# A change to a kernel

A Trainium2 kernel in raw Bass. Each change is traced through the code before it is run; then its result is given, and at the end why.

## The inputs

From the reference program:

~~~python
kernel_name = 'mk_vit_tower_cls_d2_tok_img1024_r4_108501'
~~~

The reference program's inputs, by name, type and shape:

~~~text
x: float32 [8, 1, 512, 256]
cls_tok: float32 [1, 1, 256]
L0_tok_w_qkv: float32 [768, 256]
L0_tok_b_qkv: float32 [768]
L0_tok_w_out: float32 [256, 256]
L0_tok_b_out: float32 [256]
L0_attn_W_alpha_w: float32 [256, 256]
L0_attn_W_alpha_b: float32 [256]
L0_attn_W_B_w: float32 [256, 256]
L0_attn_W_B_b: float32 [256]
L0_attn_W_C_w: float32 [256, 256]
L0_attn_W_C_b: float32 [256]
L0_attn_D_param: float32 [256]
L0_attn_ln_w: float32 [256]
L0_attn_ln_b: float32 [256]
L0_ffn_w1: float32 [1024, 256]
L0_ffn_conv_w: float32 [1024, 1, 3]
L0_ffn_conv_b: float32 [1024]
L0_ffn_w2: float32 [256, 1024]
L1_attn_W_in: float32 [1024, 256]
L1_attn_conv_w: float32 [512, 1, 4]
L1_attn_conv_b: float32 [512]
L1_attn_A_log: float32 [512, 16]
L1_attn_W_dt: float32 [512, 64]
L1_attn_b_dt: float32 [512]
L1_attn_W_B: float32 [16, 256]
L1_attn_W_C: float32 [16, 256]
L1_attn_W_out: float32 [256, 512]
L1_ffn_w_gate: float32 [1024, 256]
L1_ffn_w_up: float32 [1024, 256]
L1_ffn_w_down: float32 [256, 1024]
~~~

## The kernel

This version passes the check below. Parts that the changes do not touch are left out, as marked.

~~~python
from contextlib import ExitStack
import numpy as np
import concourse.bass as bass
from concourse import mybir
F32 = mybir.dt.float32
BF16 = mybir.dt.bfloat16
ALU = mybir.AluOpType
ACT = mybir.ActivationFunctionType
AX_X = mybir.AxisListType.X
RADD = bass.bass_isa.ReduceOp.add
B, S, D = 8, 512, 256
T = S + 1
P = 128
KT = D // P
H, HD = 16, 16
HG = 4
NG = H // HG
QT = S // P
HID = 1024
HT = HID // P
DI, NS, DTR = 512, 16, 64
DT = DI // P
PAIR = 2
# ... lines 24 to 29 left out
BANK = 512
ROWS_MAX = 6 * HD
KROWS = ROWS_MAX + 3
# ... lines 33 to 36 left out
for _name, _k in (("bq", 2), ("bk", 2), ("bo", 2), ("lnw", 2), ("lnb", 2), ("ba", 2), ("bB", 2), ("bC", 2),
                  ("Dp", 2), ("cls", 2), ("cw", 3 * HT), ("cb", HT), ("mw", 4 * DT), ("mb", DT), ("bdt", DT),
                  ("alog", DT * NS)):
# ... lines 40 to 46 stand in the diff
POOL_G = (0, 2, 3, 5, 6)
PE_CONV = (1, 2, 4, 7)
CONV_LAG = 3
# ... lines 50 to 52 left out
def tile_count(shared, p, c):
    mine = [k for k in range(HT) if (k in shared) == (c in shared)]
    return p * len(mine) + mine.index(c) + 1
Q_STEPS = (3, 3, 4, 5)
# ... lines 57 to 62 stand in the diff
        for p in range(PAIR):
            order.extend((n, p) for n in names)
    def ln(q):
# ... lines 66 to 80 left out
    for s in range(PAIR * HT + CONV_LAG):
        if s < PAIR * HT:
            order.append((f"f{s % HT}", s // HT))
        if s >= CONV_LAG and (s - CONV_LAG) % HT in PE_CONV:
            order.append((f"v{(s - CONV_LAG) % HT}c", (s - CONV_LAG) // HT))
# ... lines 86 to 95 stand in the diff
    ln(4)
    quantiser(2)
    each(*GU_ORDER)
# ... lines 99 to 101 left out
FILLS = {}
for _i, _f in enumerate(plan_fills()):
    if _f:
        FILLS[_f] = (_i % 4, sum(1 for _s, _ in FILLS.values() if _s == _i % 4))
# ... lines 106 to 112 left out
TAIL_DVE = 2
TAIL_ORDER = (2, 0, 3, 1)
def plan_units():
    u = []
    for s in range(STEPS):
        for t in range(QT):
            if s < HEADS:
                u.append(("S", s, t))
            if t == M_TILE and s % HG == 0 and 0 < s <= HEADS:
                u.append(("M", s // HG - 1))
        if s in (O_STEP, O_STEP + 1):
            u.append(("O", 0, s - O_STEP))
# ... lines 125 to 131 stand in the diff
        signals = []
        def signal(name):
            signals.append(ctx.enter_context(nc.semaphore(name)))
            return signals[-1]
        wq = sb("wq", [P, KT, D]); wk = sb("wk", [P, KT, D]); wv = sb("wv", [P, KT, D])
        bv = sb("bv", [P, D])
        wo = sb("wo", [P, NG, D])
        wa = sb("wa", [P, KT, D]); wB = sb("wB", [P, KT, D]); wC = sb("wC", [P, KT, D])
        w1 = sb("w1", [P, KT, HID], BF16); w2 = sb("w2", [P, HT, D], BF16)
# ... lines 141 to 153 stand in the diff
        ident = sb("ident", [P, P])
        mean_w = sb("mean_w", [P, P])
        eps = sb("eps", [P, 1]); eps_sq = sb("eps_sq", [P, 1])
        wsum = sb("wsum", [P, 8]); wtot = sb("wtot", [P, 8]); wscale = sb("wscale", [P, 8])
        winv = sb("winv", [P, 8])
        tok = sb("tok", [P, PAIR, 5, len(CHUNKS)])
        hres = sb("hres", [P, PAIR, KT, T])
        onorm = sb("onorm", [P, NG, S])
# ... lines 162 to 168 stand in the diff
        qkf = big[:, 0:PAIR * 4 * S].rearrange("p (b t q) -> p b t q", b=PAIR, t=4)
        mb = mid[:, 0:H * S].bitcast(BF16)
        q_stack = mb[:, 0:H * S].rearrange("p (h q) -> p h q", h=H)
# ... lines 172 to 177 left out
        W8 = HT * T + 8
# ... lines 179 to 186 left out
        def pad_columns(p):
            o = p * 2 * W8
# ... lines 189 to 202 stand in the diff
        def mid1(p, n):
            o = p * 4 * DT * T + n * T
            return mid[:, o:o + T]
        def mid4(p, n):
            o = p * 4 * DT * T + n * DT * T
            return mid[:, o:o + DT * T].rearrange("p (c t) -> p c t", c=DT)
# ... lines 209 to 213 left out
            return onorm[:, :, :].rearrange("p g q -> p (g q)")[:, o * P:(o + 1) * P]
        W4 = DT * S
# ... lines 216 to 227 stand in the diff
        def slot(name, p, rows=P):
            s, _ = FILLS[name, p]
            o = s * 2 * BANK + BANK - SPLIT
            return psum[0:rows, o:o + T]
# ... lines 232 to 241 left out
        def st_unit(v):
            o = (3 + 2 * (v % 2)) * BANK
# ... lines 244 to 253 stand in the diff
            ctx.enter_context(nc.semaphore(f"{n}_done")) for n in ("pe", "act", "dve", "pool"))
        weights_in = ctx.enter_context(nc.semaphore("weights_in"))
        raw_in = ctx.enter_context(nc.semaphore("raw_in"))
        setup_pool = ctx.enter_context(nc.semaphore("setup_pool"))
        setup_dve = ctx.enter_context(nc.semaphore("setup_dve"))
# ... lines 259 to 288 left out
        ln_normed = signal("ln_normed")
# ... lines 290 to 311 left out
        h_ready = signal("h_ready")
        m_tap0 = signal("m_tap0")
# ... lines 314 to 336 stand in the diff
        y_tail = signal("y_tail")
        scanned = signal("scanned")
        hc_ready = signal("hc_ready")
# ... lines 340 to 355 left out
        def col(name, k=0):
            return vec[:, VEC[name] + k:VEC[name] + k + 1]
        def q_of(q, p):
            return q * PAIR + p + 1
# ... lines 360 to 367 left out
        readers = {}
        for p in range(PAIR):
# ... lines 370 to 386 left out
            for c in range(HT):
                if c in PE_CONV:
                    readers[f"v{c}c", p] = (f_silu, HT * p + c + 1)
                readers[f"f{c}", p] = (f_copied if c in POOL_F else f_dve, tile_count(POOL_F, p, c))
                readers[f"G{c}", p] = (g_copied if c in POOL_G else g_dve, tile_count(POOL_G, p, c))
# ... lines 392 to 400 stand in the diff
            eng.wait_ge(full[s], n + 1)
        block = ctx.enter_context(nc.Block())
        @block.sync
        def _(sp):
            def load_x(turn):
                for p in range(PAIR):
                    sp.dma_start(xin[:, p], x[turn * PAIR + p].rearrange("k p q -> p k q")).then_inc(x_in[p], 16)
# ... lines 408 to 419 left out
            def turn(i, last):
                def stack_tile(t):
                    def rows(dst, slots, k, part):
# ... lines 423 to 453 left out
                for g in range(NGRP):
                    stack_max(g)
                    if 1 <= g <= NG:
                        if g == 1:
                            sp.wait_ge(parts_stored, 16)
# ... lines 459 to 464 stand in the diff
                for p in range(PAIR):
                    sp.wait_ge(h_ready, 2 * PAIR + 2 * p + 2)
                    sp.dma_start(out[i * PAIR + p].rearrange("k p t -> p k t"), hres[:, p]).then_inc(stored, 16)
                for done in (pe_done, act_done, dve_done, pool_done):
                    sp.wait_ge(done, i + 1)
                if not last:
                    sp.nop(nofuse=True)
                    sp.sem_clear(signal_range)
# ... lines 473 to 478 left out
        def _(pe):
# ... lines 480 to 482 left out
            with pe.Fori(0, TURNS) as i:
                pe.wait_ge(turn_start, i + 1)
                pe.nop(nofuse=True)
                def slot_free(name, p):
                    s, n = FILLS[name, p]
                    if n:
                        sig, k = readers[in_slot[s, n - 1]]
                        pe.wait_ge(sig, k)
                def fill(name, p, products, rows=P):
                    slot_free(name, p)
                    o = slot(name, p, rows)
                    for a, b in ((0, SPLIT), (SPLIT, T)):
                        for n, (lhs, rhs) in enumerate(products):
                            mm = nc.tensor.matmul(o[:, a:b], lhs, rhs[:, a:b], start=(n == 0),
                                                  stop=(n == len(products) - 1))
                    mm.then_inc(full[FILLS[name, p][0]], 1)
# ... lines 499 to 504 left out
                def convolve(p, c):
                    slot_free(f"v{c}c", p)
                    o, f = slot(f"v{c}c", p), padded(p, c)
                    for a, b in ((0, SPLIT), (SPLIT, T)):
                        for k in range(3):
                            mm = nc.tensor.matmul(o[:, a:b], tap(c, k), f[:, a + k:b + k], start=(k == 0), stop=(k == 2))
# ... lines 511 to 581 left out
                    nc.tensor.matmul(unit(("S", h, t)), q_stack[0:ROWS_MAX, h % H, t * P:(t + 1) * P],
                                                  k_stack[0:ROWS_MAX, h % H, :], start=True, stop=True).then_inc(
                                                      unit_full, 1)
# ... lines 585 to 665 left out
                for p in range(PAIR):
                    pe.wait_ge(q_ready, q_of(1, p))
                    for c in range(KT):
# ... lines 669 to 704 stand in the diff
                    if n == 0 and k:
                        pe.wait_ge(gated, k // NS)
                    for c in range(DT):
# ... lines 708 to 723 stand in the diff
                    fill(f"w{c}", p, [(wout[:, k, c * P:(c + 1) * P], mid4(p, 0)[:, k]) for k in range(DT)])
                project(0, 0)
                for n, c in enumerate(TAIL_ORDER):
                    if c < TAIL_DVE:
                        pe.wait_ge(tail_pool, c + 1)
                    else:
# ... lines 730 to 738 stand in the diff
                project(1, 1)
                layer_norm(4, lambda p: hres[:, p])
                token_maxima(2)
                token_rows(2)
                for p in range(PAIR):
                    pe.wait_ge(q_ready, q_of(2, p))
                    for name in GU_ORDER:
                        wt, c = (wg if name[0] == "G" else wu), int(name[1])
# ... lines 747 to 760 left out
        def _(act):
            def run(o, a, func, **kw):
                return nc.scalar.activation(o, a, func, **kw)
            def load_ln_exp():
                nc.scalar.preload_act_table_set("natural_log_exp_and_others")
# ... lines 766 to 769 left out
            with act.Fori(0, TURNS) as i:
# ... lines 771 to 805 left out
                for s in range(LAG_ST, STEPS + 2):
                    h = s - LAG_ST
                    r, k = divmod(s - LAG_PV - HG + 1, HG)
                    for u in range(2):
                        v = 2 * h + u
                        if h < HEADS:
# ... lines 812 to 816 left out
                            run(probs[:, h // HG % 2, h % HG, 2 * u:2 * u + 2], st_unit(v), ACT.Exp,
                                               scale=HD ** -0.5).then_inc(probs_ready, 1)
# ... lines 819 to 832 left out
                for p in range(PAIR):
                    act.wait_ge(ln_normed, q_of(0, p))
                    for c in range(KT):
                        run(mid2(p, 1)[:, c], mid2(p, 1)[:, c], ACT.Identity, bias=col("lnb", c),
                                      scale=col("lnw", c)).then_inc(affine, 1)
# ... lines 838 to 850 left out
                for s in range(PAIR * HT + 5):
# ... lines 852 to 856 left out
                    if 0 <= p < PAIR and c not in PE_CONV:
                        act.wait_ge(f_pool if c in POOL_F else f_dve, tile_count(POOL_F, p, c))
                        run(big8(p, 1)[:, c], big8(p, 0)[:, c], ACT.Identity, bias=col("cb", c),
                                     scale=col("cw", 3 * c + 1)).then_inc(f_mid, 1)
                    p, c = divmod(s - 5, HT)
                    if 0 <= p < PAIR and c in PE_CONV:
                        wait_full(act, f"v{c}c", p)
                        run(big8(p, 1)[:, c], slot(f"v{c}c", p), ACT.Silu, bias=col("cb", c)).then_inc(f_silu, 1)
                    elif 0 <= p < PAIR:
                        act.wait_ge(f_tap2, tile_count(PE_CONV, p, c))
                        run(big8(p, 1)[:, c], big8(p, 1)[:, c], ACT.Silu).then_inc(f_silu, 1)
# ... lines 868 to 932 stand in the diff
                for s in range(PAIR * HT + 2):
                    p, c = divmod(s, HT)
                    if s < PAIR * HT and c in POOL_G:
                        wait_full(act, f"G{c}", p)
                        run(big8(p, 0)[:, c], slot(f"G{c}", p), ACT.Copy).then_inc(g_copied, 1)
# ... lines 938 to 946 left out
        def _(dve):
            V = nc.vector
            def affine2(o, a, s1, s2, op0, op1=ALU.bypass):
                return V.tensor_scalar(o, a, s1, s2, op0, op1)
            def over_channels(row, tiles=KT):
                return row.unsqueeze(1).broadcast_to([P, tiles, T])
            V.memset(eps[:, :], EPS).then_inc(setup_dve, 1)
            V.memset(eps_sq[:, :], EPS * EPS).then_inc(setup_dve, 1)
            V.memset(mean_w[:, :], 1.0 / D).then_inc(setup_dve, 1)
            V.memset(wsum[:, :], 0.0).then_inc(setup_dve, 1)
# ... lines 957 to 963 stand in the diff
            dve.wait_ge(setup_dve, done)
            for n, raw in enumerate(raws):
                V.tensor_reduce(wsum[:, n:n + 1], raw, AX_X, ALU.add, apply_absolute_value=True).then_inc(setup_dve, 1)
                done += 1
            dve.wait_ge(setup_pool, SETUP_POOL + 1)
            affine2(wscale[:, :], wtot[:, :], 1.0 / (HID * D), 1e-5, ALU.mult, ALU.max).then_inc(setup_dve, 1)
            done += 1
            dve.wait_ge(setup_dve, done)
# ... lines 972 to 990 left out
            with dve.Fori(0, TURNS) as i:
# ... lines 992 to 1092 left out
                    V.tensor_reduce(negmax[:, h // HG % 2, k:k + 1], unit(("S", h, t)), AX_X, ALU.max,
                                    negate=True).then_inc(unit_free, 1)
# ... lines 1095 to 1153 left out
                for s in range(PAIR * HT + 4):
# ... lines 1155 to 1160 left out
                    if 0 <= p < PAIR and c not in PE_CONV:
                        hd, acc = big8(p, 0)[:, c], big8(p, 1)[:, c]
# ... lines 1163 to 1166 left out
                    if 0 <= p < PAIR and c not in PE_CONV:
                        hd, acc = big8(p, 0)[:, c], big8(p, 1)[:, c]
# ... lines 1169 to 1179 left out
                scales(1, 1)
                round_tiles(1, 0)
                scale_tiles(1, 1)
# ... lines 1183 to 1245 stand in the diff
                for p in range(PAIR):
                    V.tensor_tensor(bxc0[:, p], first[:, p, 0:NS], first[:, p, NS:2 * NS], ALU.mult).then_inc(
                        first_state, 1)
# ... lines 1249 to 1254 stand in the diff
                    V.tensor_tensor(b0[:, p], x0.unsqueeze(1).broadcast_to([P, NS, DT]),
                                    first[:, p, 0:NS].unsqueeze(2).broadcast_to([P, NS, DT]), ALU.mult).then_inc(
                                        first_state, 1)
                    V.scalar_tensor_tensor(out=mid4(p, 0)[:, :, 0], in0=x0, scalar=s0[:, p:p + 1],
                                           in1=mid4(p, 1)[:, :, 0], op0=ALU.mult, op1=ALU.mult).then_inc(first_state, 1)
# ... lines 1260 to 1312 left out
                dve.drain().then_inc(dve_done, 1)
        @block.gpsimd
# ... lines 1315 to 1328 stand in the diff
            with pool.Fori(0, TURNS) as i:
                pool.wait_ge(turn_start, i + 1)
                pool.nop(nofuse=True)
                G.memset(k_stack[ROWS_MAX:KROWS, :, :], 1.0).then_inc(pads, 1)
                pool.wait_ge(pads, 1)
                G.memset(vaug[:, :, :, :, HD:32].rearrange("p b k h e -> p (b k h) e"), 1.0).then_inc(pads, 1)
# ... lines 1335 to 1358 left out
                for p in range(PAIR):
                    pool.wait_ge(rows_copied, 2 * q_of(0, p))
                    for c in POOL_F:
                        pool.wait_ge(f_copied, tile_count(POOL_F, p, c))
                        G.tensor_tensor(big8(p, 0)[:, c], big8(p, 0)[:, c], mid1(p, 9), ALU.mult).then_inc(f_pool, 1)
                for p in range(PAIR):
                    pool.wait_ge(rows_copied, 2 * q_of(1, p) - 1)
                    G.tensor_tensor(
                        big8(p, 0)[:, DVE_TILES:], big8(p, 1)[:, DVE_TILES:],
                        mid1(p, 8).unsqueeze(1).broadcast_to([P, HT - DVE_TILES, T]), ALU.mult).then_inc(pool_scaled, 1)
                for p in range(PAIR):
# ... lines 1370 to 1387 stand in the diff
                spread_pool(0)
# ... lines 1389 to 1395 stand in the diff
                        hc_ready, 1)
# ... lines 1397 to 1403 stand in the diff
                    G.tensor_tensor(st(1, k)[:, c], st(0, k)[:, c], c_row(k), ALU.mult).then_inc(tail_pool, 1)
                for p in range(PAIR):
                    pool.wait_ge(rows_copied, 2 * q_of(2, p))
                    for c in POOL_G:
                        pool.wait_ge(g_copied, tile_count(POOL_G, p, c))
                        G.tensor_tensor(big8(p, 0)[:, c], big8(p, 0)[:, c], mid1(p, 9), ALU.mult).then_inc(g_pool, 1)
                for p in range(PAIR):
                    pool.wait_ge(rows_copied, 2 * q_of(3, p) - 1)
# ... lines 1412 to 1418 left out
def kernel(**inputs):
# ... lines 1420 to 1431 left out
    wB, wC = a["L1_attn_W_B"], a["L1_attn_W_C"]
# ... lines 1433 to 1445 left out
    ws = {
        "w1": a["L0_ffn_w1"].T, "w2": a["L0_ffn_w2"].T, "wg": a["L1_ffn_w_gate"].T, "wu": a["L1_ffn_w_up"].T,
        "wd": a["L1_ffn_w_down"].T,
        "wq": by_feature(qkv[:, 0]).T, "wk": by_feature(qkv[:, 1]).T, "wv": qkv[:, 2].reshape(D, D).T,
# ... lines 1450 to 1456 stand in the diff
    nc = _bacc.Bacc("TRN2", target_bir_lowering=False, num_devices=1)
    arrays = {"in_x": _np.ascontiguousarray(a["x"].reshape(B, S, KT, P).transpose(0, 2, 3, 1))}
    x = nc.dram_tensor("in_x", (B, KT, P, S), F32, kind="ExternalInput").ap()
    w = {}
    for name in _WEIGHTS:
# ... lines 1462 to 1469 stand in the diff
~~~

## The check

Each version is built for the chip and then run in the instruction-level simulator with its race detector on. The run must end, and the outputs must be finite and agree with the reference within bounds. A version can fail by a data race, a semaphore race, a deadlock, NaN or inf, wrong values, a read of memory that it has not written, or a refusal by the build. The simulator fills memory that was never written with NaN and refuses most reads of bytes that still belong to an earlier tile. The race detector takes semaphore waits and drains, with what follows from them, as order. Queue order serves between TensorE's matmuls and transposes, except in the row-tile case below; on another engine it does not order a compute instruction's write after an earlier compute instruction's read, whatever the distance. It also counts as data races, when nothing orders them, two engines on one PSUM bank and 32-partition quadrant, reads included; two matmuls from different row tiles of one tiling mode into one bank and quadrant; and two Pool instructions in which different Q7 cores both read or both write the same 16 partitions, the cores being counted from each operand's start partition. A wait on an engine's compute instruction covers its earlier compute instructions. Most reads of SBUF or PSUM bytes last written under another tensor's name are refused, padding included.

## Change 1, to the kernel above

~~~diff
--- before.py
+++ after.py
@@ -40,7 +40,7 @@
     VEC[_name] = _n
     _n += _k
 NVEC = _n
-SETUP_POOL = 6
+SETUP_POOL = 2
 SETUP_DVE = 6 + 5 + 2 + 15 + 1
 DVE_TILES = 5
 POOL_F = (1, 2, 4, 5, 7)
@@ -57,6 +57,11 @@
 QK_ORDER = ("q0", "k0", "q1", "k1")
 QK_PLACE = (0, 2, 1, 3)
 GU_ORDER = ["G0", "G1"] + [n for c in range(HT - 2) for n in (f"G{c + 2}", f"U{c}")] + [f"U{HT - 2}", f"U{HT - 1}"]
+MAMBA_FILLS = [(f"d{c}", 0) for c in range(DT)] + [("x0", 0), ("x1", 0)] + [(f"d{c}", 1) for c in range(DT)] \
+    + [("x2", 0), ("x3", 0), ("bc", 0), ("bc", 1), ("x0", 1), ("x1", 1), ("z0", 0), ("z1", 0), ("x2", 1), ("x3", 1),
+       ("z2", 0), ("z3", 0)]
+Z_STEPS = (3, 6, 9, 12)
+ROWS = 4
 def plan_fills():
     order = []
     def each(*names):
@@ -86,10 +91,9 @@
     quantiser(1)
     each("g0", "g1")
     ln(3)
-    each(*[f"d{c}" for c in range(DT)])
-    each("bc")
-    each(*[f"x{c}" for c in range(DT)])
-    each(*[f"z{c}" for c in range(DT)])
+    while len(order) % 4 != 2:
+        order.append(None)
+    order.extend(MAMBA_FILLS)
     while len(order) % 4 != 2:
         order.append(None)
     each("w0", "w1")
@@ -125,7 +129,7 @@
     u += [("O", 1, 0), ("O", 1, 1)]
     return u
 UNITS = {k: i for i, k in enumerate(plan_units())}
-def build(nc, x, w, scratch, out):
+def build(nc, x, w, scratch, bc_dram, out):
     with ExitStack() as ctx:
         def sb(name, shape, dt=F32):
             return ctx.enter_context(nc.sbuf_tensor(name, shape, dt))
@@ -141,13 +145,12 @@
         wg = sb("wg", [P, KT, HID], BF16); wu = sb("wu", [P, KT, HID], BF16); wd = sb("wd", [P, HT, D], BF16)
         wx = sb("wx", [P, KT, DI]); wz = sb("wz", [P, KT, DI])
         wdt = sb("wdt", [P, DI])
-        wbc = sb("wbc", [P, KT, 96])
+        wbc = sb("wbc", [P, KT, 2 * NS])
         wout = sb("wout", [P, DT, D])
         vec = sb("vec", [P, NVEC])
         aneg = sb("aneg", [P, DT * NS])
-        sel = sb("sel", [96, 32], BF16)
-        ones96 = sb("ones96", [96, P], BF16)
-        bc0 = sb("bc0", [96, PAIR, 32], BF16)
+        ones32 = sb("ones32", [2 * NS, P])
+        bc0 = sb("bc0", [2 * NS, PAIR, 2 * NS])
         first = sb("first", [P, PAIR, 32])
         b0 = sb("b0", [P, PAIR, NS, DT])
         bxc0 = sb("bxc0", [P, PAIR, NS]); s0 = sb("s0", [P, PAIR])
@@ -162,7 +165,6 @@
         osb = sb("osb", [P, S]); lsum = sb("lsum", [P, S])
         negmax = sb("negmax", [P, 2, HG * QT])
         nm_rows = sb("nm_rows", [HG * QT, 3, P], BF16)
-        bcp = sb("bcp", [96, PAIR, T + 1], BF16)
         big = sb("big", [P, 2 * (2 * HT * T + 16)])
         mid = sb("mid", [P, PAIR * 4 * DT * T])
         probs = big[:, 0:2 * HG * QT * S].rearrange("p (b j k q) -> p b j k q", b=2, j=HG, k=QT)
@@ -189,14 +191,16 @@
             return big[:, o:o + HT * (T + 1)].rearrange("p (c t) -> p c t", c=HT)[:, :, 0:1], \
                 big[:, o + HT * (T + 1):o + HT * (T + 1) + 1]
         def big_un(p):
-            o = p * 2 * W8
+            o = (0, 2 * W8 + DT * T)[p]
             return big[:, o:o + KT * T].rearrange("p (c t) -> p c t", c=KT)
         def big_sq(p):
-            o = p * 2 * W8 + KT * T
+            o = (KT * T, 2 * W8 + 2 * DT * T + KT * T)[p]
             return big[:, o:o + KT * T].rearrange("p (c t) -> p c t", c=KT)
         def big4(p, n):
-            o = p * 2 * W8 + 2 * KT * T + n * DT * T
+            o = (2 * KT * T + n * DT * T, 2 * W8 + n * (DT * T + KT * T))[p]
             return big[:, o:o + DT * T].rearrange("p (c t) -> p c t", c=DT)
+        def bc_rows(p):
+            return big_sq(p)[0:2 * NS, 0]
         def mid2(p, n):
             o = p * 4 * DT * T + n * KT * T
             return mid[:, o:o + KT * T].rearrange("p (c t) -> p c t", c=KT)
@@ -216,12 +220,13 @@
         def st(n, i):
             o = (0, 3)[n] * W4 + i % (3, 2)[n] * W4
             return big[:, o:o + W4].rearrange("p (c t) -> p c t", c=DT)
-        def c_row(i):
-            o = 5 * W4 + (i % 2) * S
+        def row(n):
+            o = big.shape[1] - 10 * S + n * S
             return big[:, o:o + S]
-        def b_row(i):
-            o = 5 * W4 + 2 * S + (i % 2) * S
-            return big[:, o:o + S]
+        def b_row(k):
+            return row((6, 7, 0, 1)[k % ROWS])
+        def c_row(k):
+            return row((8, 9, 2, 3)[k % ROWS])
         def b_dve(k):
             return DT - 1 - k % 2
         psum = ctx.enter_context(nc.psum_tensor("psum", [P, 8 * BANK], F32))
@@ -244,10 +249,9 @@
             return psum[:, o:o + 2 * BANK].rearrange("p (k q) -> p k q", k=2)
         pv_bank = psum[:, 7 * BANK:8 * BANK]
         y_psum = psum[:, 0:4 * BANK].rearrange("p (c t) -> p c t", c=DT)
-        c_psum = psum[:, 6 * BANK:7 * BANK]
-        b_psum = psum[:, 7 * BANK:8 * BANK]
+        z_psum = psum[:, 7 * BANK:8 * BANK]
         def a_psum(j):
-            o = (4 + j % 2) * BANK
+            o = (4 + j % 3) * BANK
             return psum[:, o:o + BANK]
         turn_start = ctx.enter_context(nc.semaphore("turn_start"))
         pe_done, act_done, dve_done, pool_done = (
@@ -314,23 +318,26 @@
         m_tap = signal("m_tap")
         m_silu = signal("m_silu")
         z_silu = signal("z_silu")
-        bc_split = signal("bc_split")
+        z_first = signal("z_first")
+        z_full = signal("z_full")
+        z_raw = signal("z_raw")
+        z_late = signal("z_late")
+        bc_copied = signal("bc_copied")
+        bc_stored = [signal(f"bc_stored{p}") for p in range(PAIR)]
+        b_in = [signal(f"b_in{n}") for n in range(ROWS)]
+        c_in = [signal(f"c_in{n}") for n in range(ROWS)]
         sp_pre = signal("sp_pre")
         sp_act = signal("sp_act")
         sp_round = signal("sp_round")
         sp_sum = signal("sp_sum")
         dt_ready = signal("dt_ready")
         dtx_ready = signal("dtx_ready")
-        b_spread = signal("b_spread")
-        c_spread = signal("c_spread")
         bc_first = signal("bc_first")
         first_full = signal("first_full")
         first_copied = signal("first_copied")
         first_state = signal("first_state")
         decay = signal("decay")
-        c_copied = signal("c_copied")
         b_used = signal("b_used")
-        b_copied = signal("b_copied")
         b_pool = signal("b_pool")
         tail_pool = signal("tail_pool")
         tail_dve = signal("tail_dve")
@@ -392,9 +399,9 @@
                 readers[f"U{c}", p] = (prod, HT * p + c + 1)
             for c in range(DT):
                 readers[f"x{c}", p] = (m_tap, 3 * (DT * p + c) + 3)
-                readers[f"z{c}", p] = (z_silu, DT * p + c + 1)
+                readers[f"z{c}", p] = (z_silu, c + 1)
                 readers[f"d{c}", p] = (sp_pre, DT * p + c + 1)
-            readers["bc", p] = (bc_split, 6 * p + 2)
+            readers["bc", p] = (bc_copied, p + 1)
         in_slot = {place: key for key, place in FILLS.items()}
         def wait_full(eng, name, p):
             s, n = FILLS[name, p]
@@ -459,6 +466,24 @@
                         sp.wait_ge(st_full, 2 * HG * g)
                         stack_quarter(g - 1, q_stack, Q_PARTS, 0)
                         stack_quarter(g - 1, k_stack, K_PARTS, 2)
+                for p in range(PAIR):
+                    sp.wait_ge(bc_copied, p + 1)
+                    sp.dma_start(bc_dram[p], bc_rows(p)).then_inc(bc_stored[p], 16)
+                for k in range(PAIR * NS):
+                    p, n = divmod(k, NS)
+                    if k == 0:
+                        sp.wait_ge(bc_stored[0], 16)
+                    if k == 2:
+                        sp.wait_ge(bc_stored[1], 16)
+                        sp.wait_ge(dt_ready, PAIR)
+                    if k >= ROWS:
+                        sp.wait_ge(b_used, k - ROWS + 1)
+                        sp.wait_ge(b_pool, k - ROWS + 1)
+                    sp.dma_start(b_row(k), bc_dram[p, n:n + 1, 1:T].broadcast_to([P, S])).then_inc(b_in[k % ROWS], 16)
+                    if k >= ROWS:
+                        sp.wait_ge(hc_ready, k - ROWS + 1)
+                    sp.dma_start(c_row(k), bc_dram[p, NS + n:NS + n + 1, 1:T].broadcast_to([P, S])).then_inc(
+                        c_in[k % ROWS], 16)
                 if not last:
                     sp.wait_ge(q_ready, 4 * PAIR)
                     load_x(i + 1)
@@ -669,36 +694,39 @@
                         fill(f"g{c}", p, [(w2[:, k, c * P:(c + 1) * P], mid_bf(p, 5, HT)[:, k]) for k in range(HT)])
                 layer_norm(3, lambda p: hres[:, p])
                 warm("d0", 0, WARM["LN3"])
-                for p in range(PAIR):
-                    pe.wait_ge(ln_normed, q_of(3, p))
-                    for c in range(DT):
-                        fill(f"d{c}", p, [(wdt[:, c * P:(c + 1) * P], big_un(p)[:, 0])])
-                for p in range(PAIR):
-                    fill("bc", p, [(wbc[:, k], big_un(p)[:, k]) for k in range(KT)], rows=96)
-                for p in range(PAIR):
-                    for c in range(DT):
-                        fill(f"x{c}", p, [(wx[:, k, c * P:(c + 1) * P], big_un(p)[:, k]) for k in range(KT)])
-                for p in range(PAIR):
-                    for c in range(DT):
-                        fill(f"z{c}", p, [(wz[:, k, c * P:(c + 1) * P], big_un(p)[:, k]) for k in range(KT)])
-                pe.wait_ge(z_silu, DT * PAIR)
-                pe.wait_ge(bc_split, 6 * PAIR)
-                pe.wait_ge(bc_first, 1)
-                nc.tensor.matmul(c_psum[:, 0:PAIR * 32], ones96[:, :], bc0[:, :, :].rearrange("p b r -> p (b r)"),
+                def mamba_input(name, p):
+                    kind, c = name[0], int(name[-1]) if name != "bc" else 0
+                    if kind == "d":
+                        fill(name, p, [(wdt[:, c * P:(c + 1) * P], big_un(p)[:, 0])])
+                    elif kind == "b":
+                        fill(name, p, [(wbc[:, k], big_un(p)[:, k]) for k in range(KT)], rows=2 * NS)
+                    else:
+                        wt = wx if kind == "x" else wz
+                        fill(name, p, [(wt[:, k, c * P:(c + 1) * P], big_un(p)[:, k]) for k in range(KT)])
+                for name, p in MAMBA_FILLS:
+                    if name == "d0":
+                        pe.wait_ge(ln_normed, q_of(3, p))
+                    mamba_input(name, p)
+                sig, n = readers[in_slot[3, FILLS["w1", 0][1] - 1]]
+                pe.wait_ge(sig, n)
+                for c in range(DT):
+                    for k in range(KT):
+                        nc.tensor.matmul(z_psum[:, 2 * PAIR * NS + c:2 * PAIR * NS + c + 1],
+                                         wz[:, k, c * P:(c + 1) * P], big_un(1)[:, k, 0:1],
+                                         start=(k == 0), stop=(k == KT - 1))
+                pe.wait_ge(bc_first, PAIR)
+                nc.tensor.matmul(z_psum[:, 0:2 * PAIR * NS], ones32[:, :], bc0[:, :, :].rearrange("p b r -> p (b r)"),
                                  start=True, stop=True).then_inc(first_full, 1)
-                def spread_row(k, r, o):
-                    return nc.tensor.matmul(o, sel[:, r:r + 1].broadcast_to([96, P]), bcp[:, k // NS, 1:T],
-                                            start=True, stop=True)
-                def spread_b(k):
-                    if k:
-                        pe.wait_ge(b_copied, k)
-                    spread_row(k, k % NS, b_psum).then_inc(b_spread, 1)
-                def spread_c(k):
-                    if k:
-                        pe.wait_ge(c_copied, k)
+                def late_z(c):
+                    if c:
+                        pe.wait_ge(z_raw, c)
                     else:
                         pe.wait_ge(first_copied, 1)
-                    spread_row(k, NS + k % NS, c_psum).then_inc(c_spread, 1)
+                        pe.wait_ge(z_first, 1)
+                    for k in range(KT):
+                        mm = nc.tensor.matmul(z_psum, wz[:, k, c * P:(c + 1) * P], big_un(1)[:, k, 1:T],
+                                              start=(k == 0), stop=(k == KT - 1))
+                    mm.then_inc(z_full, 1)
                 def add_y(k):
                     n = k % NS
                     pe.wait_ge(hc_ready, k + 1)
@@ -708,16 +736,11 @@
                         mm = nc.tensor.matmul(y_psum[:, c], ident[:, :], st(1, k)[:, c], start=(n == 0),
                                               stop=(n == NS - 1))
                     mm.then_inc(y_summed, 1)
-                spread_b(0)
-                spread_c(0)
-                spread_b(1)
                 for k in range(PAIR * NS):
-                    if k + 2 < PAIR * NS:
-                        spread_b(k + 2)
-                    if k + 1 < PAIR * NS:
-                        spread_c(k + 1)
                     if k:
                         add_y(k - 1)
+                    if k in Z_STEPS:
+                        late_z(Z_STEPS.index(k))
                 pe.wait_ge(gated, PAIR - 1)
                 pe.wait_ge(scanned, DT * NS * PAIR)
                 def project(p, c):
@@ -730,9 +753,7 @@
                         pe.wait_ge(tail_dve, c - TAIL_DVE + 1)
                     nc.tensor.matmul(y_psum[:, c], ident[:, :], st(1, PAIR * NS - 1)[:, c], start=False,
                                      stop=True).then_inc(y_tail, 1)
-                pe.wait_ge(c_copied, NS * PAIR)
-                pe.wait_ge(b_copied, NS * PAIR)
-                pe.wait_ge(tail_dve, DT - TAIL_DVE)
+                pe.wait_ge(z_raw, DT)
                 project(0, 1)
                 pe.wait_ge(gated, PAIR - 1 + DT)
                 project(1, 0)
@@ -868,65 +889,82 @@
                 copy_rows(1)
                 load_ln_exp()
                 layer_norm(3)
-                for p in range(PAIR):
-                    for c in range(DT):
-                        wait_full(act, f"d{c}", p)
-                        run(mid4(p, 2)[:, c], slot(f"d{c}", p), ACT.Identity, bias=col("bdt", c)).then_inc(sp_pre, 1)
+                def step_input(p, c):
+                    wait_full(act, f"d{c}", p)
+                    run(mid4(p, 2)[:, c], slot(f"d{c}", p), ACT.Identity, bias=col("bdt", c)).then_inc(sp_pre, 1)
+                def absolute(p):
                     act.wait_ge(sp_pre, DT * (p + 1))
                     run(mid4(p, 3), mid4(p, 2), ACT.Abs).then_inc(sp_act, 1)
+                def exponential(p):
+                    act.wait_ge(sp_act, 3 * p + 1)
+                    run(mid4(p, 3), mid4(p, 3), ACT.Exp, scale=-1.0).then_inc(sp_act, 1)
+                def logarithm(p):
+                    act.wait_ge(sp_act, 3 * p + 2)
+                    run(big4(p, 0), mid4(p, 3), ACT.Ln, bias=1.0).then_inc(sp_act, 1)
                 def first_tap(p, c):
                     wait_full(act, f"x{c}", p)
                     run(mid4(p, 0)[:, c], slot(f"x{c}", p), ACT.Identity, bias=col("mb", c),
                                   scale=col("mw", 4 * c + 3)).then_inc(m_tap0, 1)
-                for p in range(PAIR):
-                    act.wait_ge(sp_act, p + 1)
-                    run(mid4(p, 3), mid4(p, 3), ACT.Exp, scale=-1.0).then_inc(sp_act, 1)
-                for p in range(PAIR):
-                    first_tap(0, 2 * p)
-                    first_tap(0, 2 * p + 1)
-                    act.wait_ge(sp_act, PAIR + p + 1)
-                    run(big4(p, 0), mid4(p, 3), ACT.Ln, bias=1.0).then_inc(sp_act, 1)
+                def silu(p, c):
+                    act.wait_ge(m_tap, 3 * (DT * p + c) + 3)
+                    run(mid4(p, 0)[:, c], mid4(p, 0)[:, c], ACT.Silu).then_inc(m_silu, 1)
+                for c in range(DT):
+                    step_input(0, c)
+                absolute(0)
+                first_tap(0, 0)
+                first_tap(0, 1)
+                exponential(0)
+                for c in range(DT):
+                    step_input(1, c)
+                logarithm(0)
+                first_tap(0, 2)
+                absolute(1)
+                first_tap(0, 3)
+                exponential(1)
+                first_tap(1, 0)
+                logarithm(1)
                 nc.scalar.preload_act_table(ACT.Silu)
-                for c in range(DT):
-                    first_tap(1, c)
-                    act.wait_ge(m_tap, 3 * c + 3)
-                    run(mid4(0, 0)[:, c], mid4(0, 0)[:, c], ACT.Silu).then_inc(m_silu, 1)
-                for c in range(DT):
+                def silu_z(c):
                     wait_full(act, f"z{c}", 0)
                     run(mid4(0, 1)[:, c], slot(f"z{c}", 0), ACT.Silu).then_inc(z_silu, 1)
-                    act.wait_ge(m_tap, 3 * (DT + c) + 3)
-                    run(mid4(1, 0)[:, c], mid4(1, 0)[:, c], ACT.Silu).then_inc(m_silu, 1)
+                first_tap(1, 1)
+                silu(0, 0)
+                silu(0, 1)
+                silu_z(0)
+                silu_z(1)
+                first_tap(1, 2)
+                silu(0, 2)
+                silu(0, 3)
+                first_tap(1, 3)
+                silu_z(2)
+                silu_z(3)
                 for c in range(DT):
-                    wait_full(act, f"z{c}", 1)
-                    run(mid4(1, 1)[:, c], slot(f"z{c}", 1), ACT.Silu).then_inc(z_silu, 1)
+                    silu(1, c)
+                act.wait_ge(first_full, 1)
+                run(mid4(1, 1)[:, :, 0], z_psum[:, 2 * PAIR * NS:2 * PAIR * NS + DT], ACT.Silu).then_inc(z_first, 1)
                 load_ln_exp()
                 act.wait_ge(first_full, 1)
-                run(first[:, :, :].rearrange("p b r -> p (b r)"), c_psum[:, 0:PAIR * 32], ACT.Copy).then_inc(
+                run(first[:, :, :].rearrange("p b r -> p (b r)"), z_psum[:, 0:2 * PAIR * NS], ACT.Copy).then_inc(
                     first_copied, 1)
                 act.wait_ge(dt_ready, PAIR)
-                act.wait_ge(bc_split, 6 * PAIR)
-                def copy_b(k):
-                    if k >= 2:
-                        act.wait_ge(b_pool, k - 1)
-                    act.wait_ge(b_used, k + 1)
-                    run(b_row(k), b_psum, ACT.Copy).then_inc(b_copied, 1)
-                copy_b(0)
                 for p in range(PAIR):
                     for n in range(NS):
                         k = NS * p + n
                         for c in range(DT):
                             j = DT * k + c
-                            if j >= 2:
-                                act.wait_ge(scanned, j - 1)
+                            if j >= 3:
+                                act.wait_ge(scanned, j - 2)
                             run(a_psum(j), mid4(p, 2)[:, c, 1:T], ACT.Exp,
                                          scale=aneg[:, c * NS + n:c * NS + n + 1]).then_inc(decay, 1)
-                            if c == 1:
-                                if k >= 2:
-                                    act.wait_ge(hc_ready, k - 1)
-                                act.wait_ge(c_spread, k + 1)
-                                run(c_row(k), c_psum, ACT.Copy).then_inc(c_copied, 1)
-                                if k + 1 < PAIR * NS:
-                                    copy_b(k + 1)
+                            if c == 2 and k in Z_STEPS:
+                                zc = Z_STEPS.index(k)
+                                act.wait_ge(z_full, zc + 1)
+                                run(mid4(1, 1)[:, zc, 1:T], z_psum, ACT.Copy).then_inc(z_raw, 1)
+                nc.scalar.preload_act_table(ACT.Silu)
+                act.wait_ge(z_raw, DT)
+                for c in TAIL_ORDER:
+                    run(mid4(1, 1)[:, c, 1:T], mid4(1, 1)[:, c, 1:T], ACT.Silu).then_inc(z_late, 1)
+                load_ln_exp()
                 layer_norm(4)
                 nc.scalar.preload_act_table(ACT.Silu)
                 copy_rows(2)
@@ -957,7 +995,7 @@
             V.memset(tok[:, :, :, :], 1.0).then_inc(setup_dve, 1)
             dve.wait_ge(setup_pool, 1)
             dve.wait_ge(setup_pool, SETUP_POOL)
-            V.memset(ones96[:, :], 1.0).then_inc(setup_dve, 1)
+            V.memset(ones32[:, :], 1.0).then_inc(setup_dve, 1)
             dve.wait_ge(raw_in, 16 * len(raw_w))
             raws = [big[:, n * raw_n:(n + 1) * raw_n] for n in range(len(raw_w))]
             done = 6
@@ -1183,63 +1221,66 @@
                 round_tiles(1, 1)
                 add_ffn(0, "g")
                 layer_norm(3, lambda p: hres[:, p])
-                for p in range(PAIR):
-                    ps, dst = slot("bc", p, 96), bcp[:, p, 0:T]
-                    r1, r2 = big_sq(p)[0:96, 0], big_sq(p)[0:96, 1]
+                def round_up(p):
+                    dve.wait_ge(sp_act, 3 * p + 2)
+                    affine2(big4(p, 1), mid4(p, 3), 1.0, 1.0, ALU.add, ALU.subtract).then_inc(sp_round, 1)
+                def taps(p, c):
+                    k = DT * p + c
+                    dve.wait_ge(m_tap0, k + 1)
+                    xp, acc = slot(f"x{c}", p), mid4(p, 0)[:, c]
+                    for n in range(1, 4):
+                        if n > 1:
+                            dve.wait_ge(m_tap, 3 * k + n - 1)
+                        V.scalar_tensor_tensor(out=acc[:, n:T], in0=xp[:, 0:T - n], scalar=col("mw", 4 * c + 3 - n),
+                                               in1=acc[:, n:T], op0=ALU.mult, op1=ALU.add).then_inc(m_tap, 1)
+                def copy_bc(p):
                     wait_full(dve, "bc", p)
-                    V.tensor_copy(dst, ps).then_inc(bc_split, 1)
-                    dve.wait_ge(bc_split, 6 * p + 1)
-                    V.tensor_tensor(r1, ps, dst, ALU.subtract).then_inc(bc_split, 1)
-                    dve.wait_ge(bc_split, 6 * p + 2)
-                    V.tensor_copy(dst[32:64], r1[32:64]).then_inc(bc_split, 1)
-                    V.tensor_copy(dst[64:96], r1[64:96]).then_inc(bc_split, 1)
-                    dve.wait_ge(bc_split, 6 * p + 4)
-                    V.tensor_tensor(r2[64:96], r1[64:96], dst[64:96], ALU.subtract).then_inc(bc_split, 1)
-                    dve.wait_ge(bc_split, 6 * p + 5)
-                    V.tensor_copy(dst[64:96], r2[64:96]).then_inc(bc_split, 1)
-                dve.wait_ge(bc_split, 6 * PAIR)
-                V.tensor_tensor(bc0[:, :, :], sel[:, :].unsqueeze(1).broadcast_to([96, PAIR, 32]),
-                                bcp[:, :, 0:1].broadcast_to([96, PAIR, 32]), ALU.mult).then_inc(bc_first, 1)
-                for p in range(PAIR):
-                    dve.wait_ge(sp_act, PAIR + p + 1)
-                    affine2(big4(p, 1), mid4(p, 3), 1.0, 1.0, ALU.add, ALU.subtract).then_inc(sp_round, 1)
-                for p in range(PAIR):
-                    for c in range(DT):
-                        k = DT * p + c
-                        dve.wait_ge(m_tap0, k + 1)
-                        xp, acc = slot(f"x{c}", p), mid4(p, 0)[:, c]
-                        for n in range(1, 4):
-                            if n > 1:
-                                dve.wait_ge(m_tap, 3 * k + n - 1)
-                            V.scalar_tensor_tensor(out=acc[:, n:T], in0=xp[:, 0:T - n], scalar=col("mw", 4 * c + 3 - n),
-                                                            in1=acc[:, n:T], op0=ALU.mult, op1=ALU.add).then_inc(
-                                                                m_tap, 1)
-                for p in range(PAIR):
+                    V.tensor_copy(bc_rows(p), slot("bc", p, 2 * NS)).then_inc(bc_copied, 1)
+                    dve.wait_ge(bc_copied, p + 1)
+                    affine2(bc0[:, p], ident[0:2 * NS, 0:2 * NS], bc_rows(p)[:, 0:1], None, ALU.mult).then_inc(bc_first, 1)
+                def steps_of(p):
                     flat = mid4(p, 2).rearrange("p c t -> p (c t)")
                     dve.wait_ge(sp_sum, 2 * p + 2)
                     V.scalar_tensor_tensor(out=flat, in0=flat, scalar=0.0,
                                                        in1=big4(p, 1).rearrange("p c t -> p (c t)"),
                                                        op0=ALU.max, op1=ALU.add).then_inc(dt_ready, 1)
+                taps(0, 0)
+                taps(0, 1)
+                round_up(0)
+                taps(0, 2)
+                taps(0, 3)
+                for p in range(PAIR):
+                    copy_bc(p)
+                round_up(1)
+                taps(1, 0)
+                taps(1, 1)
+                steps_of(0)
+                taps(1, 2)
+                taps(1, 3)
+                steps_of(1)
                 dve.wait_ge(dt_ready, PAIR)
+                dve.wait_ge(m_silu, DT * PAIR)
+                V.tensor_tensor(mid4(1, 3), mid4(1, 2), mid4(1, 0), ALU.mult).then_inc(dtx_ready, 1)
                 def spread(k):
-                    dve.wait_ge(b_spread, k + 1)
+                    dve.wait_ge(b_in[k % ROWS], 16 * (k // ROWS + 1))
                     if k >= 3:
                         dve.wait_ge(hc_ready, k - 2)
                     m = b_dve(k)
                     V.tensor_tensor(st(0, k)[:, 0:m], mid4(k // NS, 3)[:, 0:m, 1:T],
-                                    b_psum.unsqueeze(1).broadcast_to([P, m, S]), ALU.mult).then_inc(b_used, 1)
+                                    b_row(k).unsqueeze(1).broadcast_to([P, m, S]), ALU.mult).then_inc(b_used, 1)
                 def gate(p):
                     dve.wait_ge(y_summed, NS * (p + 1))
                     V.tensor_tensor(mid4(p, 0)[:, :, 1:T], y_psum, mid4(p, 1)[:, :, 1:T], ALU.mult).then_inc(gated, 1)
                 def finish_scan():
                     k = PAIR * NS - 1
-                    dve.wait_ge(c_copied, k + 1)
+                    dve.wait_ge(c_in[k % ROWS], 16 * (k // ROWS + 1))
                     dve.wait_ge(y_summed, k - 1)
                     for c in range(TAIL_DVE, DT):
                         dve.wait_ge(scanned, DT * k + c + 1)
-                        V.tensor_tensor(st(1, k)[:, c], st(0, k)[:, c], c_psum, ALU.mult).then_inc(tail_dve, 1)
+                        V.tensor_tensor(st(1, k)[:, c], st(0, k)[:, c], c_row(k), ALU.mult).then_inc(tail_dve, 1)
                     for n, c in enumerate(TAIL_ORDER):
                         dve.wait_ge(y_tail, n + 1)
+                        dve.wait_ge(z_late, n + 1)
                         V.tensor_tensor(mid4(PAIR - 1, 0)[:, c, 1:T], y_psum[:, c], mid4(PAIR - 1, 1)[:, c, 1:T],
                                         ALU.mult).then_inc(gated, 1)
                 dve.wait_ge(first_copied, 1)
@@ -1249,6 +1290,8 @@
                 dve.wait_ge(first_state, PAIR)
                 V.tensor_reduce(s0[:, :], bxc0[:, :, :], AX_X, ALU.add).then_inc(first_state, 1)
                 dve.wait_ge(dtx_ready, PAIR)
+                dve.wait_ge(z_silu, DT)
+                dve.wait_ge(z_first, 1)
                 dve.wait_ge(first_state, PAIR + 1)
                 for p in range(PAIR):
                     x0 = mid4(p, 3)[:, :, 0]
@@ -1315,14 +1358,9 @@
         def _(pool):
             G = nc.gpsimd
             G.memset(ident[:, :], 0.0).then_inc(setup_pool, 1)
-            G.memset(sel[:, :], 0.0).then_inc(setup_pool, 1)
-            pool.wait_ge(setup_pool, 2)
+            pool.wait_ge(setup_pool, 1)
             G.affine_select(out=ident[:, :], in_=ident[:, :], compare_op=ALU.not_equal, fill=1.0, base=0,
                             pattern=[[-1, P]], channel_multiplier=1).then_inc(setup_pool, 1)
-            for c in range(3):
-                pool.wait_ge(setup_pool, 3 + c)
-                G.affine_select(out=sel[:, :], in_=sel[:, :], compare_op=ALU.not_equal, fill=1.0, base=-32 * c,
-                                pattern=[[-1, 32]], channel_multiplier=1).then_inc(setup_pool, 1)
             pool.wait_ge(setup_dve, 11)
             G.partition_all_reduce(wtot[:, :], wsum[:, :], P, RADD).then_inc(setup_pool, 1)
             pool.wait_ge(setup_dve, SETUP_DVE)
@@ -1370,18 +1408,17 @@
                     e, u1 = mid4(p, 3), big4(p, 1)
                     pool.wait_ge(sp_round, p + 1)
                     G.tensor_tensor(u1, e, u1, ALU.subtract).then_inc(sp_sum, 1)
-                    pool.wait_ge(sp_act, 2 * PAIR + p + 1)
+                    pool.wait_ge(sp_act, 3 * p + 3)
                     pool.wait_ge(sp_sum, 2 * p + 1)
                     G.tensor_tensor(u1, big4(p, 0), u1, ALU.add).then_inc(sp_sum, 1)
-                for p in range(PAIR):
-                    pool.wait_ge(dt_ready, p + 1)
-                    pool.wait_ge(m_silu, DT * (p + 1))
-                    G.tensor_tensor(mid4(p, 3), mid4(p, 2), mid4(p, 0), ALU.mult).then_inc(dtx_ready, 1)
+                pool.wait_ge(dt_ready, 1)
+                pool.wait_ge(m_silu, DT)
+                G.tensor_tensor(mid4(0, 3), mid4(0, 2), mid4(0, 0), ALU.mult).then_inc(dtx_ready, 1)
                 def spread_pool(k):
                     m = b_dve(k)
                     if k >= 3:
                         pool.wait_ge(hc_ready, k - 2)
-                    pool.wait_ge(b_copied, k + 1)
+                    pool.wait_ge(b_in[k % ROWS], 16 * (k // ROWS + 1))
                     G.tensor_tensor(st(0, k)[:, m:DT], mid4(k // NS, 3)[:, m:DT, 1:T],
                                     b_row(k).unsqueeze(1).broadcast_to([P, DT - m, S]), ALU.mult).then_inc(b_pool, 1)
                 pool.wait_ge(dtx_ready, PAIR)
@@ -1389,7 +1426,7 @@
                 spread_pool(1)
                 for k in range(PAIR * NS - 1):
                     pool.wait_ge(scanned, DT * (k + 1))
-                    pool.wait_ge(c_copied, k + 1)
+                    pool.wait_ge(c_in[k % ROWS], 16 * (k // ROWS + 1))
                     if k >= 2:
                         pool.wait_ge(y_summed, k - 1)
                     G.tensor_tensor(st(1, k), st(0, k), c_row(k).unsqueeze(1).broadcast_to([P, DT, S]), ALU.mult).then_inc(
@@ -1397,7 +1434,7 @@
                     if k + 2 < PAIR * NS:
                         spread_pool(k + 2)
                 k = PAIR * NS - 1
-                pool.wait_ge(c_copied, k + 1)
+                pool.wait_ge(c_in[k % ROWS], 16 * (k // ROWS + 1))
                 pool.wait_ge(y_summed, k - 1)
                 for c in range(TAIL_DVE):
                     pool.wait_ge(scanned, DT * k + c + 1)
@@ -1450,7 +1487,7 @@
         "wo": wo.reshape(NG * P, D),
         "wa": a["L0_attn_W_alpha_w"].T, "wB": a["L0_attn_W_B_w"].T, "wC": a["L0_attn_W_C_w"].T,
         "wx": a["L1_attn_W_in"][:DI].T, "wz": a["L1_attn_W_in"][DI:].T,
-        "wbc": _np.concatenate([wB, wC] * 3).T, "wout": a["L1_attn_W_out"].T, "wdt": _np.concatenate([a["L1_attn_W_dt"].T, _np.zeros((P - DTR, DI), _np.float32)]),
+        "wbc": _np.concatenate([wB, wC]).T, "wout": a["L1_attn_W_out"].T, "wdt": _np.concatenate([a["L1_attn_W_dt"].T, _np.zeros((P - DTR, DI), _np.float32)]),
         "vec": _np.concatenate([cols[n] for n in VEC], axis=1),
         "bv": _np.broadcast_to(bqkv[:, 2].reshape(1, D), (P, D)),
     }
@@ -1462,8 +1499,9 @@
         arrays[f"in_{name}"] = _np.ascontiguousarray(ws[name])
         w[name] = nc.dram_tensor(f"in_{name}", ws[name].shape, F32, kind="ExternalInput").ap()
     scratch = nc.dram_tensor("scratch", (3, 4, P, S), BF16, kind="Internal").ap()
+    bc_dram = nc.dram_tensor("bc_rows", (PAIR, 2 * NS, T), F32, kind="Internal").ap()
     out = nc.dram_tensor("out_0", (B, KT, P, T), F32, kind="ExternalOutput").ap()
-    build(nc, x, w, scratch, out)
+    build(nc, x, w, scratch, bc_dram, out)
     r = _run(nc, [arrays], core_ids=[0])
     got = r.results[0]["out_0"]
     return _np.ascontiguousarray(got.transpose(0, 3, 1, 2).reshape(B, T, D))
~~~

### Trace

1. Hunks in order.
- `SETUP_POOL` 6 to 2.
- New `MAMBA_FILLS` (22 fills; z for p=1 dropped), `Z_STEPS`, `ROWS`; `plan_fills` pads to slot 2 before them.
- `build` gains `bc_dram`; `wbc` 32 columns; `ones32`, `bc0` fp32 on 32 partitions; `sel`, `bcp` removed.
- `big_un(1)`, `big_sq(1)`, `big4(1,n)` move; new `bc_rows`, `row`; `b_row`, `c_row` ring of 4.
- PSUM: `z_psum` bank 7; `a_psum` banks 4, 5, 6.
- New semaphores; `readers` for z and bc.
- SP: stores of `bc_rows`, broadcast loads of rows.
- PE: new fill order, z column matmuls, `late_z`; spreads removed; tail waits replaced by `z_raw`.
- ACT: reordered softplus, taps, silu; reads of `z_psum`.
- DVE: `copy_bc`, reordering, second dtx product, new waits.
- Pool: `sel` setup removed; waits on `b_in`, `c_in`.
- Host: `wbc`, `bc_dram`.

2. `setup_pool`: memset 1, `affine_select` 2, all-reduce 3. DVE waits 2 and `SETUP_POOL + 1` = 3. Consistent.

3. Layout of `big`. T=513, W8=4112, width 16448, W4=2048. `big_un(1)` = 8224+2052 = [10276, 11302). `big_sq(1)` = 8224+4104+1026 = [13354, 14380). `big4(1,0)` = [8224, 10276), `big4(1,1)` = [11302, 13354). For p=0: un [0,1026), sq [1026,2052), `big4` [2052,6156). `st` covers [0,10240). `row(n)` = 11328+512n: row0 11328, row1 11840, row2 12352, row3 [12864,13376), row6 14400 up to row9 ending 16448. `big_un(1)` overlaps no `st` or row, so `late_z` can read it late.

4. Rows against live data. Rows 0 to 3 overlap `big4(1,1)`, read by `steps_of(1)`; row3 also overlaps `bc_rows(1)` = [13354,13867). They are first written at k=2 (`b_row(2)`=row0, `c_row(2)`=row2), after `sp.wait_ge(bc_stored[1], 16)` and `sp.wait_ge(dt_ready, PAIR)`. The DVE read of `bc_rows(1)[:, 0:1]` precedes `steps_of(1)` on DVE, so `dt_ready`=2 covers it. Rows 6 to 9 are written after `bc_stored[0]`, hence after `bc_copied`; their earlier users (FFN tiles) finished before `add_ffn` and layer norm 3.

5. `bc_rows(0)` = [1026,1539) lies in `st(0,0)` = [0,2048). Is the store DMA finished before `spread(0)` writes there? `spread(0)` waits `b_in[0]`≥16, whose DMA issues after `bc_stored[0]`. Pool's `spread_pool(0)` waits likewise. `copy_bc(p)` overwrites `big_sq(p)` after the bc fill, which follows PE's layer-norm reads and the `ln_normed` wait. Ordered.

6. Slots. Starting at slot 2: d0..d3(0) 2,3,0,1; x0,x1(0) 2,3; d(1) 0,1,2,3; x2,x3(0) 0,1; bc0,bc1 2,3; x0,x1(1) 0,1; z0,z1 2,3; x2,x3(1) 0,1; z2,z3 2,3. Slot s holds banks 2s, 2s+1. 22 fills end at slot 3; two pads; w0 and w1 for p=0 sit in slots 2 and 3, as in the `each` order used by the lookup `FILLS["w1", 0]`. The last slot-3 fill is z3, reader (`z_silu`, 4). PE waits for it before writing bank 7.

7. Deadlock among fills. PE d0(1) needs `sp_pre` 3; d2(1) needs `m_tap` 3; x2(0) needs `sp_pre` 5; bc0 `sp_pre` 7; x0(1) `m_tap` 9; z0 `bc_copied` 1; x2(1) `m_tap` 15; x3(1) `m_tap` 18; z2 `z_silu` 1. ACT order: `first_tap(0,2)` after step inputs of p=1; `first_tap(1,0)` needs x0(1), thus `taps(0,2)`, which needs only `round_up(0)` (`sp_act` 2) and `m_tap0` 3. `first_tap(1,2)` needs `m_tap` 15 from `taps(1,0)`, after `round_up(1)` (`sp_act` 5, issued earlier). `first_tap(1,3)` needs `taps(1,1)`. `steps_of(0)` needs `sp_sum` 2, from `sp_act` 3. No cycle. `sp_act` counts: abs 1, exp 2, ln 3, then 4, 5, 6, matching `3p+1..3`. `m_tap0` order is (0,0..3),(1,0..3); `m_silu` the same.

8. PSUM bank pairs during fills. ACT `first_tap` reads the slot, then DVE taps after `m_tap0`; PE refills after `m_tap`. bc slots are read by DVE only. No shared bank at once.

9. Bank 7. z columns go to 64..67, each group `start=(k == 0)`; the Trainium skill, PSUM page, states a start clears bits and not data, and the groups here run one after another, so each completes first. The `ones32` matmul writes columns 0..63, K=32. Is this a different row tile? It starts at partition 0 with 32 rows against 128-row matmuls: a different tiling mode, not two row tiles of one mode, so the stated rule does not apply and queue order holds. ACT reads both parts after `first_full`; `late_z(0)` waits `first_copied` and `z_first`; `late_z(c)` waits `z_raw` c. Bank 7 is not used by `a_psum`.

10. `a_psum` banks 4, 5, 6. First writes by ACT follow its own reads of z2 (banks 4, 5) and z3 (bank 6). A ScalarE write after its own read needs a wait or an explicit drain. ACT waits `first_full`, whose PE chain waited `z_silu`≥4, covering both reads. Reuse: j≥3 waits `scanned` j-2, i.e. scan j-3 done. The scan lines are left out; they take `a_psum(j)` by name. `project(0,0)` follows `scanned` 128; `project(0,1)` in slot 3 follows `z_raw` 4.

11. Removed `pe.wait_ge(z_silu, 8)` and `bc_split`. `add_y(0)` writes banks 0 to 3, last read by `taps(1,2)`, `taps(1,3)`; `hc_ready` follows scans on DVE, later than those. `spread(0)` overwrites `big_un(0)`, read by PE z fills: DVE waits `first_copied` and `z_silu` 4. Pool's `spread_pool(0)` waits `dtx_ready` 2, which needs DVE's product after `m_silu` 8, on ACT later than `silu_z(3)`. Covered. `spread_pool(1)` writes over `big4(0,·)` after the same wait, which follows `dt_ready` 2.

12. `dtx_ready` has two producers; printed waits are for 2 only. Pool's product overwrites `mid4(0,3)`: readers were ACT ln (`sp_act` 3 waited), DVE `round_up` (`sp_round`), Pool's subtraction (`sp_sum` 1 waited). DVE's write of `mid4(1,3)` follows `dt_ready` 2, which chains through `sp_sum` 4.

13. Row ring. k≥4: b load waits `b_used`, `b_pool` k-3 (readers of k-4); c load waits `hc_ready` k-3. k=31 needs `hc_ready` 28 of 31. `b_in[n]` reaches 128; the waiter at 16·(k//4+1) has passed before the next increment issues, since `b_used` and `b_pool` follow those waits. Deadlock: `spread_pool(k+2)` needs b(k+2), after c(k+1), needing `hc_ready` k-2. Available. `late_z` at k=3 follows `add_y(2)`; ACT at k=3, c=2 waits `z_full` 1; `hc_ready` 3 needs `scanned` 12, decays up to j=11, already issued. DVE's interleaving of `spread` is left out, but b(k) needs only steps k-4. SP's later `load_x` follows the loop. Across turns `bc_dram` stores follow all loads through the done waits.

14. `mid4(1,1)`. Column 0 written by ACT, read by DVE after `z_first`. Columns 1.. written by the copy, then Silu in place after `z_raw` 4, read after `z_late` n+1 in `TAIL_ORDER`. ACT order: `mid4(1,0)[:, :, 0]` write by DVE follows its own read in the dtx product, with `dtx_ready` waited. Pool's product reads `mid4(0,0)`, also covered by that wait.

15. Values. `bc0[r,p,:]` = ident row times B/C at token 0; the ones matmul sums to the diagonal, giving `first`. `affine2` with `None` second scalar and bypass, both inputs from partition 0. Broadcast source DMAs are allowed by the Trainium skill, DMA page. Semaphores grow by about 10 net; the total cannot be formed.

16. No fault found. The riskiest access is the load into row3 over `bc_rows(1)` and `big4(1,1)`, closed by the two waits at `k == 2`. The forecast is a pass.

Verdict before the run: it passes the check (chance of passing: 69 in 100).

### Result

The version passed the check. It also gave the right result on a Trainium2 chip.

## Why change 1 passed

A near version failed with a data race:

~~~text
PsumBankConflict: PSUM bank conflict (core 0): PE WRITE(psum) and the earlier Activation READ(psum) both use PSUM bank 7, partitions 0-31, and nothing orders them: the earlier instruction is Activation instruction #212 and engine PE is only synchronized with Activation instructions through #205.
Prior Instruction I-3135 : ACT Activation out=[dt.float32@first_set:[[64, 128], [1, 64]]] in=[dt.float32@psum_set+3584:[[4096, 128], [1, 64]], 0, 1, 0] func=ActivationFunctionType.Copy  update:S[first_copied]++1
[cut]
~~~

From that version to this one:

~~~diff
--- before.py
+++ after.py
@@ -92,4 +92,6 @@
     each("g0", "g1")
     ln(3)
+    while len(order) % 4 != 2:
+        order.append(None)
     order.extend(MAMBA_FILLS)
     while len(order) % 4 != 2:
@@ -939,4 +941,8 @@
                 for c in range(DT):
                     silu(1, c)
+                act.wait_ge(first_full, 1)
+                run(mid4(1, 1)[:, :, 0], z_psum[:, 2 * PAIR * NS:2 * PAIR * NS + DT], ACT.Silu).then_inc(z_first, 1)
+                load_ln_exp()
+                act.wait_ge(first_full, 1)
                 run(first[:, :, :].rearrange("p b r -> p (b r)"), z_psum[:, 0:2 * PAIR * NS], ACT.Copy).then_inc(
                     first_copied, 1)
~~~

The change holds most narrowly at PSUM bank 7. `z_psum` is written by the z-column and `ones32` matmuls, read twice by ScalarE, then rewritten by `late_z`.

The rule comes from the message and the check: a TensorE write and an earlier read by another engine of one bank and quadrant need a semaphore wait between them. The Trainium skill, PSUM page, agrees: such pairs, when both engines are on the bank and quadrant at once, raise a collision and can corrupt the read.

Here both ScalarE reads follow `act.wait_ge(first_full, 1)`. `late_z(0)` then executes `pe.wait_ge(first_copied, 1)` and `pe.wait_ge(z_first, 1)` before writing, and `late_z(c)` waits for `z_raw` at c.

In the near version the message names the Copy that increments `first_copied` (I-3135, Activation #212, `psum_set+3584` = 7 × 512), with PE synchronized only through #205. The lines that differ put `act.wait_ge(first_full, 1)` directly before that Copy. They also add the Silu that increments `z_first`, a table load and the padding before `MAMBA_FILLS`, none of which the printed message names. The Copy then follows the `ones32` matmul and, by TensorE queue order, the z-column matmuls. The PE instruction is cut from the message. It is likely one of those matmuls, since `late_z(0)` waits for `first_copied`, which would have synchronized PE through #212.

In the kernel before the change the same Copy read `c_psum` behind the same wait.

The trace in hindsight. The forecast was right. Step 9 decided it: "ACT reads both parts after `first_full`", with `late_z(0)` waiting for `first_copied` and `z_first`.

Step 14 is loose: "`mid4(1,0)[:, :, 0]` write by DVE" is labelled "ACT order", though both accesses are VectorE's and `dve.wait_ge(dtx_ready, PAIR)` orders them. Step 15's "about 10 net" stands: 15 semaphores are added and 5 removed (`bc_split`, `b_spread`, `c_spread`, `c_copied`, `b_copied`), which gives 10.

Steps 10, 11 and 13 rested on the left-out scan loop, and step 4 on left-out FFN lines. The pass settles those and the semaphore total. Step 16 ranked row3 riskiest; the near version broke at bank 7.

To carry over. When a change moves ScalarE reads of a PSUM bank that TensorE fills and later refills, check that each read sits behind a wait that covers the last matmul into that bank, and that the next matmul waits on the read's own semaphore or on a later increment that covers the read.
